# A change to a kernel

A Trainium2 kernel in raw Bass. Each change is traced through the code before it is run; then its result is given, and at the end why.

## The inputs

From the reference program:

~~~python
kernel_name = 'mk_gnn_resnorm_d2_gnn_r8_f3c02a'
~~~

The reference program's inputs, by name, type and shape:

~~~text
x: float32 [1250, 768]
src: int32 [40000]
dst: int32 [40000]
edge_type_3: int32 [40000]
node_type_3: int32 [1250]
L0_gnn_W_fc: float32 [64, 64]
L0_gnn_attn_l: float32 [12, 64]
L0_gnn_attn_r: float32 [12, 64]
L0_gnn_W_res: float32 [64, 64]
L1_gnn_node_emb: float32 [3, 128]
L1_gnn_w_rel1: float32 [3, 896, 896]
L1_gnn_w_root1: float32 [896, 896]
L1_gnn_b1: float32 [896]
L1_gnn_w_rel2: float32 [3, 896, 768]
L1_gnn_w_root2: float32 [896, 768]
L1_gnn_b2: float32 [768]
L1_gnn_w_rel3: float32 [3, 768, 768]
L1_gnn_w_root3: float32 [768, 768]
L1_gnn_b3: float32 [768]
~~~

## The kernel

This version passes the check below. Parts that the changes do not touch are left out, as marked.

~~~python
from contextlib import ExitStack
import concourse.bass as bass
from concourse import mybir
ALU = mybir.AluOpType
ACT = mybir.ActivationFunctionType
AX = mybir.AxisListType
F32 = mybir.dt.float32
F32R = mybir.dt.float32r
BF16 = mybir.dt.bfloat16
FP16 = mybir.dt.float16
I32 = mybir.dt.int32
U16 = mybir.dt.uint16
N = 1250
T = 125
NT = N // T
E = 40000
CH = 125
NCH = E // CH
CG = 4
# ... lines 20 to 22 left out
EJ = NCH // EQ
R = 3
# ... lines 25 to 27 left out
KEY = R * WD
BANK = NT // 2
MAGIC = 12582912.0
EXACT = 4096.0
H = 12
HD = 64
D = H * HD
KX = D // 128
D1 = D + 128
SLOPE = 0.2
EPS = 1e-5
# ... lines 39 to 41 left out
def count_matrices(nc, io, dram, csum, nbr, score_cols, ident):
    with ExitStack() as ctx:
        sb = lambda name, shape, dt: ctx.enter_context(nc.sbuf_tensor(name, shape, dt))
        ps = lambda name, shape, dt: ctx.enter_context(nc.psum_tensor(name, shape, dt))
        sem = lambda name: ctx.enter_context(nc.semaphore(name))
# ... lines 47 to 68 left out
        stage = sb("ct_stage", [T + 1, 2, R, NT, T], F32)
# ... lines 70 to 79 left out
        res = sb("res_tile", [T, 2, D // 2], F32)
        rows = sb("score_rows", [2 * H, T], F32)
# ... lines 82 to 93 left out
        half = sem("csum_half"); summed = sem("summed"); turned_c = sem("turned_c"); tp_free = sem("tp_free")
# ... lines 95 to 105 left out
        block = ctx.enter_context(nc.Block())
        @block.sync
        def _(sp):
# ... lines 109 to 151 left out
        def _(pool):
            nc.gpsimd.memset(u[:], 0.0).then_inc(cleared, 1)
            nc.gpsimd.memset(wresT[:], 0.0).then_inc(cleared, 1)
            nc.gpsimd.iota(iota_rem[:], [[1, T], [0, REM_B]], channel_multiplier=0, allow_small_or_imprecise_dtypes=True).then_inc(consts, 1)
            nc.gpsimd.iota(iota_key[:], [[R * N, NT], [N, R], [1, WD]], channel_multiplier=0, allow_small_or_imprecise_dtypes=True).then_inc(consts, 1)
            nc.gpsimd.iota(minus_w[:], [[-WD, NW]], channel_multiplier=0, allow_small_or_imprecise_dtypes=True).then_inc(consts, 1)
            nc.gpsimd.iota(num[:, 0], [[1, NRUN]], base=1, channel_multiplier=0, allow_small_or_imprecise_dtypes=True).then_inc(consts, 1)
            nc.gpsimd.iota(num[:, 1], [[-1, NRUN]], base=NRUN, channel_multiplier=0, allow_small_or_imprecise_dtypes=True).then_inc(consts, 1)
            nc.gpsimd.iota(wst[:], [[WD - 1, 2]], channel_multiplier=WD, allow_small_or_imprecise_dtypes=True).then_inc(consts, 1)
            nc.gpsimd.memset(oh_rem[:, T], 1.0).then_inc(consts, 1)
            nc.gpsimd.memset(nob[:], NOEDGE).then_inc(consts, 1)
            nc.gpsimd.memset(zero[:], 0.0).then_inc(consts, 1)
            with pool.Fori(0, NT // 2) as tt:
                for b in range(2):
                    tile_staged(pool, tt, b)
                    g = tt * 2 + b
                    pool.wait_ge(csum_kept, g)
                    pool.wait_ge(turned_c, g)
                    nc.gpsimd.tensor_tensor(csf[:], stage[0:T, b, 0], stage[0:T, b, 1], ALU.add).then_inc(half, 1)
                    pool.wait_ge(half, g + 1)
                    nc.gpsimd.tensor_tensor(csf[:], csf[:], stage[0:T, b, 2], ALU.add).then_inc(summed, 1)
        @block.vector
        def _(dve):
# ... lines 175 to 199 left out
            for b in range(2):
                q = slice(b * HD, (b + 1) * HD)
                uq = u[q].rearrange("p k c -> p (k c)")
                for m in range(2):
                    at = m * H + b
# ... lines 205 to 262 left out
        def _(act):
# ... lines 264 to 268 left out
            def keep_products(g):
                act.wait_ge(proj_done, g + 1)
                act.wait_ge(proj_out, g * 32)
                at = score_cols[:, :, bass.ds(g, 1), :]
# ... lines 273 to 312 left out
        def _(pe):
            pe.wait_ge(keyed, 2)
            for m, ed in enumerate((rem[:], key[:])):
                for q in range(EQ):
                    ins = nc.tensor.transpose(tp[0:CH, m, q * EJ:(q + 1) * EJ], ed[:, q], ident[0:EJ, 0:EJ])
# ... lines 318 to 320 left out
            nc.tensor.transpose(sc[:, 1, 0:HD], wres2[:].rearrange("e b d -> e (b d)"),
                                ident[0:HD, 0:HD]).then_inc(small_turned, 1)
# ... lines 323 to 334 left out
            def window(tt, w):
                p = w % 2
                wi = tt * (2 * WT) + w
                lo, hi = run_range(pe, wi)
# ... lines 339 to 341 left out
                with pe.Fori(lo, hi) as q:
                    n = pe.snap(items)
                    for b in range(CG):
                        pe.wait_ge(oh_ready[b], n + 1)
                        for m in range(2):
                            ins = nc.tensor.matmul(win[:, p, m, 0:BANK * KEY], oh_rem[:, :, bass.ds(q * CG + b, 1)].rearrange("e s c -> e (s c)"),
                                                   oh_key[:, b, m * BANK * KEY:(m + 1) * BANK * KEY],
                                                   start=False, stop=False, skip_group_check=True)
                        ins.then_inc(oh_used[b], 1)
                    pe.reg_add(items, items, 1)
                zeros_onto(p, 1, False).then_inc(win_full[p], 1)
            def turn_x(g):
                pe.wait_ge(x_in, g * 16 + 16)
                if not (isinstance(g, int) and g == 0):
                    pe.wait_ge(tp_free, g * 3 - 3)
                for k in range(KX):
                    ins = nc.tensor.transpose(tp[:, k // 3, (k % 3) * T:(k % 3 + 1) * T],
                                              xs[:, k * 128:(k + 1) * 128], ident[0:T, 0:T])
                ins.then_inc(xt_turned, 1)
            def products(g):
# ... lines 362 to 368 left out
                for k in range(KX):
                    ins = nc.tensor.matmul(sc[0:2 * H, 1, 0:T], u[:, k], xT[:, k // 3, k % 3],
                                           start=k == 0, stop=k == KX - 1)
                ins.then_inc(proj_done, 1)
            def turn_sum(tt, b, last=False):
# ... lines 374 to 377 left out
                for s in range(NT):
                    ins = nc.tensor.transpose(tp[0:T, s // 4, (s % 4) * T:(s % 4 + 1) * T], csf[:, s],
                                              ident[0:T, 0:T])
                ins.then_inc(turned_c, 1)
# ... lines 382 to 390 left out
            with pe.Fori(0, NT // 2 - 1) as tt:
# ... lines 392 to 398 left out
def identity(nc, ident):
    with nc.semaphore("id_zero") as id_zero, nc.semaphore("id_done") as id_done, nc.Block() as block:
        @block.gpsimd
        def _(pool):
            nc.gpsimd.memset(ident[:], 0.0).then_inc(id_zero, 1)
# ... lines 404 to 410 stand in the diff
        a1 = sb("a1_all", [T, 2, N], F32)
# ... lines 412 to 418 stand in the diff
        block = ctx.enter_context(nc.Block())
        @block.sync
        def _(sp):
            sp.dma_start(rows[:, 0], dram["scores"][1]).then_inc(a2_in, 16)
            for h in range(H):
                if h >= 2:
# ... lines 425 to 440 stand in the diff
                    nc.vector.tensor_tensor_reduce(junk[:, t % 2], a1[:, h % 2], nbr[:, t], 1.0, -3e38,
                                                   ALU.subtract, ALU.max, tops[:, t, h:h + 1]).then_inc(maxed, 1)
            dve.wait_ge(turned, 1)
            for m, k in enumerate((4, 4, 2)):
                nc.vector.tensor_copy(rows[:, 1, m * 4 * T:(m * 4 + k) * T], pm[0:H, m, 0:k * T]).then_inc(dv, 1)
            dve.wait_ge(dv, 3)
            dve.wait_ge(a2_in, 16)
            nc.vector.tensor_tensor(rows[:, 2], rows[:, 0], rows[:, 1], ALU.add).then_inc(dv, 1)
            dve.wait_ge(dv, 4)
            nc.vector.scalar_tensor_tensor(out=rows[:, 1], in0=rows[:, 2], scalar=SLOPE, in1=rows[:, 2],
                                           op0=ALU.mult, op1=ALU.max).then_inc(dv, 1)
            dve.wait_ge(dv, 5)
            nc.vector.tensor_tensor(rows[:, 2], rows[:, 0], rows[:, 1], ALU.subtract)
            nc.vector.scalar_tensor_tensor(out=rows[:, 3], in0=rows[:, 0], scalar=SLOPE, in1=rows[:, 1],
# ... lines 455 to 460 stand in the diff
            ins.then_inc(turned, 1)
def attention_sum(nc, io, dram, x, res, score_cols, csum, ident):
    with ExitStack() as ctx:
        sb = lambda name, shape, dt: ctx.enter_context(nc.sbuf_tensor(name, shape, dt))
        ps = lambda name, shape, dt: ctx.enter_context(nc.psum_tensor(name, shape, dt))
        sem = lambda name: ctx.enter_context(nc.semaphore(name))
        uv = sb("uv", [T, 2, 2, N], F32)
        ex = sb("ex", [T, 2, 2, N], F32)
        pw = sb("pw", [T, 2, N], F32)
        xh = sb("xh", [T, 2, NT, HD + 1], F32)
        oT = sb("oT", [HD + 1, N], F32)
# ... lines 472 to 484 left out
        block = ctx.enter_context(nc.Block())
        @block.sync
        def _(sp):
            sp.dma_start(wfc[:], io["L0_gnn_W_fc"]).then_inc(w_in, 16)
            with sp.Fori(0, H // 2) as hh:
                for b in range(2):
                    sp.wait_ge(uv_used[b], hh)
                    for m in range(2):
                        sp.dma_start(uv[:, b, m], dram["uv"][m, bass.ds(hh * 2 + b, 1), :].to_broadcast([T, N])
                                     ).then_inc(uv_in[b], 16)
        @block.gpsimd
        def _(pool):
            nc.gpsimd.memset(wfcT[:], 0.0).then_inc(w_clear, 1)
            nc.gpsimd.memset(xh[:], 1.0).then_inc(w_clear, 1)
            pool.wait_ge(w_clear, 2)
            with pool.Fori(0, H // 2) as hh:
                for b in range(2):
                    pool.wait_ge(o_full[b], hh)
                    nc.gpsimd.tensor_copy(xh[:, b, :, 0:HD], x[:, :, bass.ds((hh * 2 + b) * HD, HD)]
                                          ).then_inc(xh_ready[b], 1)
        @block.scalar
        def _(act):
            def keep_sum(hh, b):
                act.wait_ge(o_full[b], hh + 1)
                act.wait_ge(f_full, hh * 2 + b)
                for c, (o, w) in enumerate(ROWS):
                    nc.scalar.copy(oT[:, o:o + w], po[:, b, c, 0:w]).then_inc(o_kept, 1)
            def head(hh, b, before=None):
                act.wait_ge(uv_in[b], hh * 32 + 32)
                for s in range(NT):
                    if s == 2 and before:
                        keep_sum(*before)
                    act.wait_ge(p_ready, (hh * 2 + b) * NT + s - (s > 0 or b > 0))
                    for m in range(2):
                        ins = nc.scalar.activation(ex[:, s % 2, m], uv[:, b, m], ACT.Exp,
                                                   bias=score_cols[:, m, s, bass.ds(hh * 2 + b, 1)])
                        ins.then_inc(e_ready, 1)
                nc.scalar.drain().then_inc(uv_used[b], 1)
            run_heads(act, head, keep_sum)
        @block.vector
        def _(dve):
# ... lines 526 to 529 left out
            def divide(hh, b):
# ... lines 531 to 535 left out
                nc.vector.reciprocal(rden[:], den[:]).then_inc(dn, 1)
                dve.wait_ge(dn, g * 2 + 2)
                for t in range(NT):
                    at = res[:, t, bass.ds(g * HD, HD)]
                    nc.vector.scalar_tensor_tensor(out=at, in0=sums[:, t // 5, t % 5, 0:HD],
                                                   scalar=rden[:, t // 5, t % 5:t % 5 + 1], in1=at,
                                                   op0=ALU.mult, op1=ALU.add).then_inc(f_used, 1)
            def head(hh, b, before=None):
                for s in range(NT):
# ... lines 545 to 551 left out
                    nc.vector.scalar_tensor_tensor(out=pw[:, s % 2], in0=ex[:, s % 2, 0], scalar=CAP, in1=csum[:, s, :],
                                                   op0=ALU.min, op1=ALU.mult).then_inc(p_ready, 1)
            run_heads(dve, head, divide)
        @block.tensor
        def _(pe):
            pe.wait_ge(w_in, 16)
            nc.tensor.transpose(pf[0:HD, 0, 0:HD], wfc[:], ident[0:HD, 0:HD]).then_inc(w_turned, 1)
            pe.wait_ge(w_kept, 2)
            def turn(hh, b):
                g = hh * 2 + b
                pe.wait_ge(o_kept, g * 3 + 3)
                pe.wait_ge(f_used, g * NT)
                for t in range(NT):
                    ins = nc.tensor.matmul(pf[:, t // 5, (t % 5) * (HD + 1):(t % 5 + 1) * (HD + 1)],
                                           oT[:, t * T:(t + 1) * T], wfcT[:], start=True, stop=True)
                ins.then_inc(f_full, 1)
            def head(hh, b, before=None):
                pe.wait_ge(xh_ready[b], hh + 1)
                for s in range(NT):
                    if s == 4 and before:
                        turn(*before)
                    pe.wait_ge(p_ready, (hh * 2 + b) * NT + s + 1)
                    for c, (o, w) in enumerate(ROWS):
                        ins = nc.tensor.matmul(po[:, b, c, 0:w], xh[:, b, s, :], pw[:, s % 2, o:o + w],
                                               start=s == 0, stop=s == NT - 1)
                    ins.then_inc(p_used, 1)
                pe.drain().then_inc(o_full[b], 1)
            run_heads(pe, head, turn)
def run_heads(eng, head, after):
    head(0, 0)
    with eng.Fori(0, H // 2 - 1) as hh:
        head(hh, 1, (hh, 0))
# ... lines 584 to 700 stand in the diff
        self.typed = n == 0
        self.KT = din // 128
        self.S = NG * self.KT
        self.fills = [(self.KT + 1) // 2, self.KT // 2]
        self.before = before
        self.steps = before.steps + (R + 1) * before.S if before else 0
# ... lines 707 to 723 stand in the diff
        ct_in = [sem(f"ct_in{b}") for b in range(3)]
# ... lines 725 to 730 stand in the diff
            def load(L, q, src, k):
                sp.wait_ge(w_lo_done, L.weights + q * L.KT + k - (k > 0))
                sp.dma_start(w_raw[:, k % 2, 0:L.dout], src).then_inc(w_in[k % 2], 16)
            for L in PLANS:
                w_root, w_rel = io[f"L1_gnn_w_root{L.n + 1}"], io[f"L1_gnn_w_rel{L.n + 1}"]
                if L.before:
                    sp.wait_ge(out_done, L.before.outs + NT)
                sp.dma_start(bc[:, 0:L.dout], io[f"L1_gnn_b{L.n + 1}"].rearrange("(a n) -> a n", a=1)
                             .to_broadcast([T, L.dout])).then_inc(bias_in, 16)
                for k in range(L.KT):
                    load(L, 0, w_root[k * 128:(k + 1) * 128, :], k)
# ... lines 742 to 749 stand in the diff
                        pool.wait_ge(agg_done, L.steps + (r * NG + (3, 4, NG + 1, NG + 2, NG)[g]) * L.KT)
                        pool.dma_start(ct[:, CT_SLOT[g]].bitcast(F32),
                                       dram["ct"][bass.ds(r, 1), g].rearrange("a (s p) d -> (a p) s d", p=T)
# ... lines 753 to 763 stand in the diff
                    fill = (L.n * R + r) * CT_USES[slot] + (g // 2 if slot < 2 else 0)
                    pe.wait_ge(ct_in[slot], (fill + 1) * 16)
                f = slice(k * 128, (k + 1) * 128)
                typed = L.typed and k == L.KT - 1
                rows = R if typed else 128
                left = (lambda s: [hot[:, s]]) if typed else (lambda s: [h_hi[:, s, f], h_lo[:, s, f]])
                if r is None:
                    pairs = [(h, identr[:, j]) for j in range(2) for h in left(2 * g + j)]
                else:
                    pairs = [(h, ct[:, CT_SLOT[g], s]) for s in range(NT) for h in left(s)]
                for i, (a, b) in enumerate(pairs):
                    if not exact:
                        a, b = f32(a), f32(b)
                    ins = nc.tensor.matmul(pa[0:rows, n % 2, 0:GP], a, b, start=i == 0, stop=i == len(pairs) - 1)
                ins.then_inc(agg_done, 1)
            def product(L, q, n, r, exact):
                g, k = divmod(n, L.KT)
                typed = L.typed and k == L.KT - 1
                if g == 0 and typed:
                    b = k % 2
                    pe.wait_ge(w_in[b], (L.filled[b] + q * L.fills[b] + k // 2 + 1) * 16)
                    if r is not None:
                        pe.wait_ge(w_lo_done, L.weights + q * L.KT)
                    for c in range(2):
                        ins = nc.tensor.matmul(pw[:, c, 0:L.half], embT[:], w_raw[:, b, c * L.half:(c + 1) * L.half],
                                               start=True, stop=True)
                    ins.then_inc(emb_w, 1)
# ... lines 791 to 806 stand in the diff
            def sweep(L, q, r=None, exact=True):
                aggregate(L, q, 0, r, exact)
                for n in range(L.S):
                    if n + 1 < L.S:
                        aggregate(L, q, n + 1, r, exact)
                    product(L, q, n, r, exact)
            big = pe.alloc_register("big_counts")
            pe.reg_load(big, many[0:1, 0:1])
            for L in PLANS:
                sweep(L, 0)
                with pe.Fori(0, R) as r:
                    with pe.If_eq(big, 0):
                        sweep(L, r + 1, r)
                    with pe.Else():
# ... lines 821 to 834 stand in the diff
                        b = k % 2
                        if root and L.before:
                            P = L.before
                            act.wait_ge(prod_done, L.steps - P.KT + min(k, P.KT - 1) + 1)
                        if not root:
                            act.wait_ge(prod_done, L.steps + (q * NG - 1) * L.KT + k + 1)
                        if L.typed and k == L.KT - 1:
                            act.wait_ge(emb_w, q + 1)
                            nc.scalar.copy(w_hi[0:R, k, 0:L.dout].rearrange("p (c n) -> p c n", c=2),
                                           pw[:, :, 0:L.half]).then_inc(w_hi_done, 1)
# ... lines 845 to 871 stand in the diff
                    t = 2 * g + j
                    at = acc[:, t, 0:L.dout].rearrange("p (c n) -> p c n", c=2)
# ... lines 874 to 887 stand in the diff
                        dve.wait_ge(w_hi_done, L.weights + q * L.KT + k + 1)
                        if L.typed and k == L.KT - 1:
                            halves = lambda ap: ap.rearrange("p (c n) -> p c n", c=2)
                            nc.vector.tensor_tensor(halves(w_lo[0:R, k, 0:L.dout]), pw[:, :, 0:L.half],
                                                    halves(w_hi[0:R, k, 0:L.dout].bitcast(F32)),
                                                    ALU.subtract).then_inc(w_lo_done, 1)
# ... lines 894 to 903 stand in the diff
                                            g_hi[0:rows, n % 3].bitcast(F32), ALU.subtract).then_inc(lo_done, 1)
                    if k == 0 and g > 0:
                        output(L, q, g - 1, r)
# ... lines 907 to 954 stand in the diff
def kernel(**inputs):
    import numpy as np
    import concourse.bacc as bacc
    from concourse.bass_utils import run_bass_kernel_spmd
    nc = bacc.Bacc("TRN2", target_bir_lowering=False, num_devices=1)
    arrays = {f"in_{n}_dram": np.ascontiguousarray(inputs[n]) for n in _INS}
    io = {n: nc.dram_tensor(f"in_{n}_dram", arrays[f"in_{n}_dram"].shape,
                            mybir.dt.from_np(arrays[f"in_{n}_dram"].dtype), kind="ExternalInput").ap() for n in _INS}
    out = nc.dram_tensor("out_0_dram", (N, D), F32, kind="ExternalOutput").ap()
    build(nc, io, out)
    return run_bass_kernel_spmd(nc, [arrays], core_ids=[0]).results[0]["out_0_dram"]
~~~

## The check

Each version is built for the chip and then run in the instruction-level simulator with its race detector on. The run must end, and the outputs must be finite and agree with the reference within bounds. A version can fail by a data race, a semaphore race, a deadlock, NaN or inf, wrong values, a read of memory that it has not written, or a refusal by the build. The simulator fills memory that was never written with NaN and refuses most reads of bytes that still belong to an earlier tile. The race detector takes semaphore waits and drains, with what follows from them, as order. Queue order serves between TensorE's matmuls and transposes, except in the row-tile case below; on another engine it does not order a compute instruction's write after an earlier compute instruction's read, whatever the distance. It also counts as data races, when nothing orders them, two engines on one PSUM bank and 32-partition quadrant, reads included; two matmuls from different row tiles of one tiling mode into one bank and quadrant; and two Pool instructions in which different Q7 cores both read or both write the same 16 partitions, the cores being counted from each operand's start partition. A wait on an engine's compute instruction covers its earlier compute instructions. Most reads of SBUF or PSUM bytes last written under another tensor's name are refused, padding included.

## Change 1, to the kernel above

~~~diff
--- before.py
+++ after.py
@@ -404,7 +404,8 @@
             pool.wait_ge(id_zero, 1)
             nc.gpsimd.affine_select(out=ident[:], in_=ident[:], compare_op=ALU.not_equal, fill=1.0, base=0,
                                     pattern=[[-1, 128]], channel_multiplier=1).then_inc(id_done, 1)
-def attention_maxima(nc, io, dram, x, res, nbr, ident):
+def attention_maxima(nc, io, dram, x, res, nbr, node, ident):
+    identr, inv, hot, embT, many = node
     with ExitStack() as ctx:
         sb = lambda name, shape, dt: ctx.enter_context(nc.sbuf_tensor(name, shape, dt))
         sem = lambda name: ctx.enter_context(nc.semaphore(name))
@@ -412,7 +413,18 @@
         junk = sb("junk", [T, 2, N], F32)
         tops = sb("tops", [T, NT, H], F32)
         rows = sb("rows_b2", [H, 4, N], F32)
+        nt = sb("nt", [T, NT], I32)
+        ntf = sb("ntf", [T, NT], F32)
+        kind = sb("kind", [T, NT, R], F32)
+        emb = sb("emb", [R, 128], F32)
+        part = sb("deg_part", [NT * R, NT, T], F32)
+        deg = sb("deg", [NT * R, T], F32)
+        top_col = sb("top_col", [T, 1], F32)
+        top = sb("top", [1, 1], F32)
         pm = ctx.enter_context(nc.psum_tensor("pm", [128, 3, 512], F32))
+        pd = ctx.enter_context(nc.psum_tensor("pdeg", [128, 512], F32))
+        small_in = sem("small_in"); kinds = sem("kinds"); dc = sem("dv_c0"); deg_sum = sem("deg_sum")
+        deg_turned = sem("deg_turned"); most_in = sem("most_in")
         a1_in = [sem(f"a1_in{b}") for b in range(2)]
         maxed = sem("maxed"); x_in = sem("x_in_b2")
         a2_in = sem("a2_in"); turned = sem("tops_turned"); dv = sem("dv_b2"); uv_out = sem("uv_out")
@@ -425,16 +437,45 @@
                     sp.wait_ge(maxed, (h - 1) * NT)
                 sp.dma_start(a1[:, h % 2], dram["scores"][0, h:h + 1, :].to_broadcast([T, N])).then_inc(a1_in[h % 2], 16)
                 if h == 1:
+                    with nc.allow_non_contiguous_dma(reason="1250 numbers"):
+                        sp.dma_start(nt[:], io["node_type_3"].rearrange("(t p) -> p t", p=T)).then_inc(small_in, 16)
+                    sp.dma_start(emb[:], io["L1_gnn_node_emb"]).then_inc(small_in, 16)
+                    sp.dma_start(part[:], dram["deg"].rearrange("t (r s d) -> (t r) s d", r=R, s=NT)).then_inc(small_in, 16)
                     sp.dma_start(x, io["x"].rearrange("(t p) f -> p t f", p=T)).then_inc(x_in, 16)
-                    sp.dma_start(res[:], dram["res"].rearrange("(t p) f -> p t f", p=T)).then_inc(x_in, 16)
+                    sp.dma_start(res, dram["res"].rearrange("(t p) f -> p t f", p=T)).then_inc(x_in, 16)
             sp.wait_ge(x_in, 32)
             sp.wait_ge(dv, 6)
             sp.dma_start(dram["uv"].rearrange("m h n -> h m n"), rows[:, 2:4]).then_inc(uv_out, 16)
             sp.wait_ge(uv_out, 16)
+        @block.gpsimd
+        def _(pool):
+            nc.gpsimd.iota(kind[:], [[0, NT], [1, R]], channel_multiplier=0, allow_small_or_imprecise_dtypes=True).then_inc(kinds, 1)
+        def node_tables(dve):
+            dve.wait_ge(small_in, 48)
+            dve.wait_ge(kinds, 1)
+            nc.vector.tensor_copy(ntf[:], nt[:]).then_inc(dc, 1)
+            dve.wait_ge(dc, 1)
+            nc.vector.tensor_tensor(hot[:], kind[:], ntf[:, :, None].to_broadcast([T, NT, R]), ALU.is_equal)
+            nc.vector.tensor_reduce(deg[:], part[:].rearrange("q s d -> q d s"), AX.X, ALU.add).then_inc(deg_sum, 1)
+            for j in range(2):
+                nc.vector.tensor_copy(identr[:, j, j * T:(j + 1) * T], ident[0:T, 0:T])
+                nc.vector.tensor_scalar(identr[:, j, (1 - j) * T:(2 - j) * T], ident[0:T, 0:T], 0.0, None, ALU.mult)
+            dve.wait_ge(deg_turned, 1)
+            nc.vector.tensor_copy(embT[:], pd[:, 64:64 + R])
+            nc.vector.tensor_scalar(inv[:], pd[0:T, 0:NT * R], 1.0, None, ALU.max).then_inc(dc, 1)
+            nc.vector.tensor_reduce(top_col[:], pd[0:T, 0:NT * R], AX.X, ALU.max).then_inc(most_in, 1)
+            dve.wait_ge(dc, 2)
+            nc.vector.reciprocal(inv[:], inv[:])
+            dve.wait_ge(deg_turned, 2)
+            nc.vector.tensor_reduce(top[:], pd[0:1, 128:128 + T], AX.X, ALU.max).then_inc(dc, 1)
+            dve.wait_ge(dc, 3)
+            nc.vector.tensor_scalar(many[:], top[:], EXACT, None, ALU.is_gt)
         @block.vector
         def _(dve):
             for h in range(H):
                 dve.wait_ge(a1_in[h % 2], (h // 2 + 1) * 16)
+                if h == 1:
+                    node_tables(dve)
                 for t in range(NT):
                     if h or t >= 2:
                         dve.wait_ge(maxed, h * NT + t - 1)
@@ -455,6 +496,12 @@
                                            op0=ALU.mult, op1=ALU.subtract).then_inc(dv, 1)
         @block.tensor
         def _(pe):
+            pe.wait_ge(small_in, 48)
+            nc.tensor.transpose(pd[:, 64:64 + R], emb[:], ident[0:R, 0:R])
+            pe.wait_ge(deg_sum, 1)
+            nc.tensor.transpose(pd[0:T, 0:NT * R], deg[:], ident[0:NT * R, 0:NT * R]).then_inc(deg_turned, 1)
+            pe.wait_ge(most_in, 1)
+            nc.tensor.transpose(pd[0:1, 128:128 + T], top_col[:], ident[0:T, 0:T]).then_inc(deg_turned, 1)
             pe.wait_ge(maxed, H * NT)
             for t in range(NT):
                 ins = nc.tensor.transpose(pm[0:H, t // 4, (t % 4) * T:(t % 4 + 1) * T], tops[:, t, :], ident[0:T, 0:T])
@@ -584,117 +631,10 @@
         head(hh + 1, 0, (hh, 1))
     head(H // 2 - 1, 1, (H // 2 - 1, 0))
     after(H // 2 - 1, 1)
-def norm_tiles(nc, x, res, dram, name):
-    with ExitStack() as ctx:
-        sb = lambda n, shape, dt: ctx.enter_context(nc.sbuf_tensor(n + name, shape, dt))
-        sem = lambda n: ctx.enter_context(nc.semaphore(n + name))
-        st = sb("st", [T, NT, 2, 6], F32)
-        mv = sb("mv", [T, NT, 2], F32)
-        ve = sb("ve", [T, 3, NT], F32)
-        added = sem("ln_added"); stats = sem("ln_stats"); aggr = sem("ln_aggr"); ve_s = sem("ln_ve")
-        rooted = sem("ln_rooted"); normed = sem("ln_normed"); out_s = sem("ln_out")
-        block = ctx.enter_context(nc.Block())
-        @block.vector
-        def _(dve):
-            for t in range(NT):
-                nc.vector.scalar_tensor_tensor(out=x[:, t], in0=res[:, t, 0:D], scalar=0.0, in1=x[:, t],
-                                               op0=ALU.max, op1=ALU.add).then_inc(added, 1)
-            for t in range(NT):
-                dve.wait_ge(added, t + 1)
-                for m in range(2):
-                    nc.vector.bn_stats(st[:, t, m], x[:, t, m * 384:(m + 1) * 384]).then_inc(stats, 1)
-            for t in range(NT):
-                dve.wait_ge(stats, 2 * t + 2)
-                nc.vector.bn_aggr(mv[:, t], st[:, t]).then_inc(aggr, 1)
-            dve.wait_ge(aggr, NT)
-            nc.vector.tensor_scalar(ve[:, 0], mv[:, :, 1], EPS, None, ALU.add).then_inc(ve_s, 1)
-            dve.wait_ge(rooted, 1)
-            nc.vector.reciprocal(ve[:, 2], ve[:, 1]).then_inc(ve_s, 1)
-            dve.wait_ge(ve_s, 2)
-            for t in range(NT):
-                nc.vector.tensor_scalar(x[:, t], x[:, t], mv[:, t, 0:1], ve[:, 2, t:t + 1], ALU.subtract,
-                                        ALU.mult).then_inc(normed, 1)
-        @block.scalar
-        def _(act):
-            act.wait_ge(ve_s, 1)
-            nc.scalar.activation(ve[:, 1], ve[:, 0], ACT.Sqrt).then_inc(rooted, 1)
-        @block.sync
-        def _(sp):
-            for t in range(NT):
-                sp.wait_ge(normed, t + 1)
-                sp.dma_start(dram[t * T:(t + 1) * T, :], x[:, t]).then_inc(out_s, 16)
-            sp.wait_ge(out_s, 16 * NT)
 GP = 2 * T
 NG = N // GP
 CT_SLOT = [0, 1, 0, 1, 2]
 CT_USES = [2, 2, 1]
-def node_state(nc, io, dram, h_hi, h_lo, acc, hot, embT, identr, inv, many, ident):
-    with ExitStack() as ctx:
-        sb = lambda name, shape, dt: ctx.enter_context(nc.sbuf_tensor(name, shape, dt))
-        sem = lambda name: ctx.enter_context(nc.semaphore(name))
-        nt = sb("nt", [T, NT], I32)
-        ntf = sb("ntf", [T, NT], F32)
-        kind = sb("kind", [T, NT, R], F32)
-        emb = sb("emb", [R, 128], F32)
-        part = sb("deg_part", [NT * R, NT, T], F32)
-        deg = sb("deg", [NT * R, T], F32)
-        top_col = sb("top_col", [T, 1], F32)
-        top = sb("top", [1, 1], F32)
-        pd = ctx.enter_context(nc.psum_tensor("pdeg", [128, 512], F32))
-        small_in = sem("small_in"); x_in = [sem(f"x1_in{b}") for b in range(2)]; kinds = sem("kinds")
-        dv = sem("dv_c0"); deg_sum = sem("deg_sum"); deg_turned = sem("deg_turned"); most_in = sem("most_in")
-        hi = sem("hi_c0"); lo = sem("lo_c0")
-        block = ctx.enter_context(nc.Block())
-        @block.sync
-        def _(sp):
-            with nc.allow_non_contiguous_dma(reason="1250 numbers"):
-                sp.dma_start(nt[:], io["node_type_3"].rearrange("(t p) -> p t", p=T)).then_inc(small_in, 16)
-            sp.dma_start(emb[:], io["L1_gnn_node_emb"]).then_inc(small_in, 16)
-            sp.dma_start(part[:], dram["deg"].rearrange("t (r s d) -> (t r) s d", r=R, s=NT)).then_inc(small_in, 16)
-            for b in range(2):
-                sp.dma_start(acc[:, b * 5:b * 5 + 5, 0:D],
-                             dram["x1"][b * 5 * T:(b + 1) * 5 * T, :].rearrange("(t p) f -> p t f", p=T)).then_inc(x_in[b], 16)
-        @block.gpsimd
-        def _(pool):
-            nc.gpsimd.iota(kind[:], [[0, NT], [1, R]], channel_multiplier=0, allow_small_or_imprecise_dtypes=True).then_inc(kinds, 1)
-        @block.tensor
-        def _(pe):
-            pe.wait_ge(small_in, 48)
-            nc.tensor.transpose(pd[:, 64:64 + R], emb[:], ident[0:R, 0:R])
-            pe.wait_ge(deg_sum, 1)
-            nc.tensor.transpose(pd[0:T, 0:NT * R], deg[:], ident[0:NT * R, 0:NT * R]).then_inc(deg_turned, 1)
-            pe.wait_ge(most_in, 1)
-            nc.tensor.transpose(pd[0:1, 128:128 + T], top_col[:], ident[0:T, 0:T]).then_inc(deg_turned, 1)
-        @block.vector
-        def _(dve):
-            dve.wait_ge(small_in, 48)
-            dve.wait_ge(kinds, 1)
-            nc.vector.tensor_copy(ntf[:], nt[:]).then_inc(dv, 1)
-            dve.wait_ge(dv, 1)
-            nc.vector.tensor_tensor(hot[:], kind[:], ntf[:, :, None].to_broadcast([T, NT, R]), ALU.is_equal)
-            nc.vector.tensor_reduce(deg[:], part[:].rearrange("q s d -> q d s"), AX.X, ALU.add).then_inc(deg_sum, 1)
-            dve.wait_ge(deg_turned, 1)
-            nc.vector.tensor_copy(embT[:], pd[:, 64:64 + R])
-            nc.vector.tensor_scalar(inv[:], pd[0:T, 0:NT * R], 1.0, None, ALU.max).then_inc(dv, 1)
-            nc.vector.tensor_reduce(top_col[:], pd[0:T, 0:NT * R], AX.X, ALU.max).then_inc(most_in, 1)
-            dve.wait_ge(dv, 2)
-            nc.vector.reciprocal(inv[:], inv[:]).then_inc(dv, 1)
-            for j in range(2):
-                nc.vector.tensor_copy(identr[:, j, j * T:(j + 1) * T], ident[0:T, 0:T])
-                nc.vector.tensor_scalar(identr[:, j, (1 - j) * T:(2 - j) * T], ident[0:T, 0:T], 0.0, None, ALU.mult)
-            dve.wait_ge(deg_turned, 2)
-            nc.vector.tensor_reduce(top[:], pd[0:1, 128:128 + T], AX.X, ALU.max).then_inc(dv, 1)
-            dve.wait_ge(dv, 4)
-            nc.vector.tensor_scalar(many[:], top[:], EXACT, None, ALU.is_gt)
-            for t in range(NT):
-                dve.wait_ge(hi, t + 1)
-                nc.vector.tensor_tensor(h_lo[:, t, 0:D], acc[:, t, 0:D], h_hi[:, t, 0:D].bitcast(F32),
-                                        ALU.subtract).then_inc(lo, 1)
-        @block.scalar
-        def _(act):
-            for t in range(NT):
-                act.wait_ge(x_in[t // 5], 16)
-                nc.scalar.copy(h_hi[:, t, 0:D], acc[:, t, 0:D]).then_inc(hi, 1)
 class Plan:
     def __init__(self, n, din, dout, before=None):
         self.n, self.dout, self.half = n, dout, dout // 2
@@ -707,17 +647,22 @@
         self.weights = before.weights + (R + 1) * before.KT if before else 0
         self.filled = [before.filled[b] + (R + 1) * before.fills[b] if before else 0 for b in range(2)]
         self.outs = n * (R + 1) * NT
-        self.turned = (n - 1) * NT
+        self.turned = n * NT
 PLANS = []
 for _n, (_din, _dout) in enumerate(((D1, D1), (D1, D), (D, D))):
     PLANS.append(Plan(_n, _din, _dout, PLANS[-1] if PLANS else None))
-def rgcn_layers(nc, io, dram, bufs):
-    h_hi, h_lo, hot, embT, acc, w_hi, w_lo, w_raw, g_hi, g_lo, ct, bc, identr, inv, many = bufs
+def rgcn_layers(nc, io, dram, out, bufs):
+    f32 = lambda ap: ap.bitcast(F32)
+    h_hi, h_lo, hot, embT, acc, w_hi, w_lo, w_raw, g_hi, g_lo, ct, bc, identr, inv, many, res, back = bufs
     with ExitStack() as ctx:
         sem = lambda name: ctx.enter_context(nc.semaphore(name))
         pa = ctx.enter_context(nc.psum_tensor("pa", [128, 2, 512], F32))
-        pp = ctx.enter_context(nc.psum_tensor("pp", [T, 2, 2, 512], F32))
-        pw = ctx.enter_context(nc.psum_tensor("emb_w_sum", [R, 2, 512], F32))
+        pp = ctx.enter_context(nc.psum_tensor("pp", [T, 3, 2, 512], F32))
+        pw = pp[0:R, 2]
+        sb = lambda name, shape: ctx.enter_context(nc.sbuf_tensor(name, shape, F32))
+        st = sb("norm_stats", [T, 2, 2, 6])
+        mv = sb("norm_mean_var", [T, 2, 2])
+        ve = sb("norm_var_eps", [T, 3, 2])
         bias_in = sem("bias_in")
         w_in = [sem(f"w_raw_in{b}") for b in range(2)]
         w_hi_done = sem("w_hi_done"); w_lo_done = sem("w_lo_done"); emb_w = sem("emb_w")
@@ -725,6 +670,8 @@
         agg_done = sem("agg_done"); hi_done = sem("g_hi_done"); lo_done = sem("g_lo_done")
         prod_done = sem("prod_done"); out_done = sem("out_done")
         h_hi_done = sem("h_hi_done"); h_lo_done = sem("h_lo_done")
+        norm_dv = sem("norm_dv"); rooted = sem("norm_rooted"); normed = sem("normed"); x1_out = [sem(f"x1_out{b}") for b in range(2)]
+        back_in = sem("x1_back"); out_out = sem("out_out")
         block = ctx.enter_context(nc.Block())
         @block.sync
         def _(sp):
@@ -742,8 +689,27 @@
                 with sp.Fori(0, R) as r:
                     for k in range(L.KT):
                         load(L, r + 1, w_rel[bass.ds(r, 1), k * 128:(k + 1) * 128, :].rearrange("a p n -> (a p) n"), k)
+            sp.wait_ge(prod_done, PLANS[2].steps)
+            for b in range(2):
+                sp.wait_ge(x1_out[b], 32 * ((NG + 1 - b) // 2))
+            for g in range(NG):
+                sp.wait_ge(out_out, 32 * g)
+                for j in range(2):
+                    t = 2 * g + j
+                    sp.dma_start(back[j], dram["x1"][t * T:(t + 1) * T, :]).then_inc(back_in, 16)
+                for j in range(2):
+                    t = 2 * g + j
+                    sp.wait_ge(normed, NT + t + 1)
+                    sp.dma_start(out[t * T:(t + 1) * T, :], back[j]).then_inc(out_out, 16)
+            sp.wait_ge(out_out, 16 * NT)
         @block.gpsimd
         def _(pool):
+            for g in range(NG):
+                if g >= 2:
+                    pool.wait_ge(x1_out[g % 2], 32 * (g // 2))
+                for t in range(2 * g, 2 * g + 2):
+                    pool.wait_ge(normed, t + 1)
+                    pool.dma_start(dram["x1"][t * T:(t + 1) * T, :], acc[:, t, 0:D]).then_inc(x1_out[g % 2], 16)
             for L in PLANS:
                 with pool.Fori(0, R) as r:
                     for g in range(NG):
@@ -753,11 +719,10 @@
                                        ).then_inc(ct_in[CT_SLOT[g]], 16)
         @block.tensor
         def _(pe):
-            f32 = lambda ap: ap.bitcast(F32)
             def aggregate(L, q, n, r, exact):
                 g, k = divmod(n, L.KT)
                 pe.wait_ge(lo_done, L.steps + q * L.S + n - (n > 0))
-                if r is None and k == 0 and L.before:
+                if r is None and k == 0:
                     pe.wait_ge(h_lo_done, L.turned + 2 * g + 2)
                 if r is not None and k == 0:
                     slot = CT_SLOT[g]
@@ -791,16 +756,17 @@
                 pe.wait_ge(lo_done, L.steps + q * L.S + n + 1)
                 if g == 0:
                     pe.wait_ge(w_lo_done, L.weights + q * L.KT + k + 1)
-                if k == 0:
-                    pe.wait_ge(out_done, L.outs + (q * NG + g) * 2)
                 rows = R if typed else 128
                 parts = [(g_hi, w_hi), (g_hi, w_lo), (g_lo, w_hi)]
                 if typed and exact:
                     parts.pop()
                 for j in range(2):
+                    t = 2 * g + j
+                    if k == 0:
+                        pe.wait_ge(out_done, L.outs + q * NT + (t - 2 if t > 2 else 0))
                     for i, (gm, wm) in enumerate(parts):
                         for c in range(2):
-                            ins = nc.tensor.matmul(pp[:, j, c, 0:L.half], gm[0:rows, n % 3, j * T:(j + 1) * T],
+                            ins = nc.tensor.matmul(pp[:, t % 3, c, 0:L.half], gm[0:rows, n % 3, j * T:(j + 1) * T],
                                                    wm[0:rows, k, c * L.half:(c + 1) * L.half],
                                                    start=k == 0 and i == 0, stop=k == L.KT - 1 and i == len(parts) - 1)
                 ins.then_inc(prod_done, 1)
@@ -821,14 +787,20 @@
                         sweep(L, r + 1, r, False)
         @block.scalar
         def _(act):
+            def root_of_variance(i):
+                act.wait_ge(norm_dv, i * 10 + 9)
+                nc.scalar.activation(ve[:, 1], ve[:, 0], ACT.Sqrt).then_inc(rooted, 1)
             def turn(L, g):
                 for t in range(2 * g, 2 * g + 2):
-                    act.wait_ge(agg_done, L.steps)
-                    act.wait_ge(out_done, L.outs - NT + t + 1)
-                    nc.scalar.activation(h_hi[:, t, 0:L.before.dout], acc[:, t, 0:L.before.dout],
-                                         ACT.Relu).then_inc(h_hi_done, 1)
-            def sweep(L, q):
-                root = isinstance(q, int)
+                    if L.before:
+                        act.wait_ge(agg_done, L.steps)
+                        act.wait_ge(out_done, L.outs - NT + t + 1)
+                        nc.scalar.activation(h_hi[:, t, 0:L.before.dout], acc[:, t, 0:L.before.dout],
+                                             ACT.Relu).then_inc(h_hi_done, 1)
+                    else:
+                        act.wait_ge(normed, t + 1)
+                        nc.scalar.copy(h_hi[:, t, 0:D], acc[:, t, 0:D]).then_inc(h_hi_done, 1)
+            def sweep(L, q, root=False, final=False):
                 for n in range(L.S):
                     g, k = divmod(n, L.KT)
                     if g == 0:
@@ -845,27 +817,73 @@
                         else:
                             act.wait_ge(w_in[b], (L.filled[b] + q * L.fills[b] + k // 2 + 1) * 16)
                             nc.scalar.copy(w_hi[:, k, 0:L.dout], w_raw[:, b, 0:L.dout]).then_inc(w_hi_done, 1)
-                    if root and L.before and k == 0 and g == 0:
+                    if root and n == 0:
+                        if not L.before:
+                            root_of_variance(0)
                         turn(L, 0)
-                    if root and L.before and k == 2 and g + 1 < NG:
-                        turn(L, g + 1)
+                    if root and g + 1 < NG:
+                        if not L.before and k == 4:
+                            root_of_variance(g + 1)
+                        if k == (2 if L.before else 5):
+                            turn(L, g + 1)
+                    if final and g and k == 4:
+                        root_of_variance(NG + g - 1)
                     rows = R if L.typed and k == L.KT - 1 else 128
                     act.wait_ge(agg_done, L.steps + q * L.S + n + 1)
                     act.wait_ge(prod_done, L.steps + q * L.S + (n - 2 if n >= 3 else 0))
                     nc.scalar.copy(g_hi[0:rows, n % 3], pa[0:rows, n % 2, 0:GP]).then_inc(hi_done, 1)
             for L in PLANS:
-                sweep(L, 0)
-                with act.Fori(0, R) as r:
+                sweep(L, 0, root=True)
+                final = L is PLANS[-1]
+                with act.Fori(0, R - final) as r:
                     sweep(L, r + 1)
+                if final:
+                    sweep(L, R, final=True)
+                    root_of_variance(2 * NG - 1)
         @block.vector
         def _(dve):
+            def normalize(i, stage, tiles, more):
+                c = i * 10
+                if stage < 2:
+                    j = stage
+                    nc.vector.scalar_tensor_tensor(out=tiles[j], in0=more[j], scalar=0.0, in1=tiles[j],
+                                                   op0=ALU.max, op1=ALU.add).then_inc(norm_dv, 1)
+                    dve.wait_ge(norm_dv, c + j * 3 + 1)
+                    for m in range(2):
+                        nc.vector.bn_stats(st[:, j, m], tiles[j][:, m * 384:(m + 1) * 384]).then_inc(norm_dv, 1)
+                elif stage == 2:
+                    dve.wait_ge(norm_dv, c + 6)
+                    for j in range(2):
+                        nc.vector.bn_aggr(mv[:, j], st[:, j]).then_inc(norm_dv, 1)
+                    dve.wait_ge(norm_dv, c + 8)
+                    nc.vector.tensor_scalar(ve[:, 0], mv[:, :, 1], EPS, None, ALU.add).then_inc(norm_dv, 1)
+                else:
+                    dve.wait_ge(rooted, i + 1)
+                    nc.vector.reciprocal(ve[:, 2], ve[:, 1]).then_inc(norm_dv, 1)
+                    dve.wait_ge(norm_dv, c + 10)
+                    for j in range(2):
+                        nc.vector.tensor_scalar(tiles[j], tiles[j], mv[:, j, 0:1], ve[:, 2, j:j + 1],
+                                                ALU.subtract, ALU.mult).then_inc(normed, 1)
+            def first_norm(g, stage):
+                at = range(2 * g, 2 * g + 2)
+                normalize(g, stage, [acc[:, t, 0:D] for t in at], [res[:, t] for t in at])
+            def last_norm(g, stage):
+                if stage == 0:
+                    dve.wait_ge(back_in, 32 * (g + 1))
+                if stage < 2:
+                    dve.wait_ge(out_done, PLANS[-1].outs + R * NT + 2 * g + stage + 1)
+                normalize(NG + g, stage, back, [acc[:, t, 0:D] for t in range(2 * g, 2 * g + 2)])
             def turn(L, g):
                 for t in range(2 * g, 2 * g + 2):
                     dve.wait_ge(h_hi_done, L.turned + t + 1)
-                    P = L.before
-                    nc.vector.scalar_tensor_tensor(out=h_lo[:, t, 0:P.dout], in0=acc[:, t, 0:P.dout], scalar=0.0,
-                                                   in1=h_hi[:, t, 0:P.dout].bitcast(F32), op0=ALU.max,
-                                                   op1=ALU.subtract).then_inc(h_lo_done, 1)
+                    if L.before:
+                        P = L.before
+                        nc.vector.scalar_tensor_tensor(out=h_lo[:, t, 0:P.dout], in0=acc[:, t, 0:P.dout], scalar=0.0,
+                                                       in1=f32(h_hi[:, t, 0:P.dout]), op0=ALU.max,
+                                                       op1=ALU.subtract).then_inc(h_lo_done, 1)
+                    else:
+                        nc.vector.tensor_tensor(h_lo[:, t, 0:D], acc[:, t, 0:D], f32(h_hi[:, t, 0:D]),
+                                                ALU.subtract).then_inc(h_lo_done, 1)
             def output(L, q, g, r):
                 dve.wait_ge(prod_done, L.steps + (q * NG + g + 1) * L.KT)
                 for j in range(2):
@@ -874,14 +892,16 @@
                     if r is None:
                         if j == 0 and g == 0:
                             dve.wait_ge(bias_in, 16 * (L.n + 1))
-                        nc.vector.tensor_tensor(at, pp[:, j, :, 0:L.half],
+                        if not L.before:
+                            dve.wait_ge(x1_out[g % 2], 32 * (g // 2 + 1))
+                        nc.vector.tensor_tensor(at, pp[:, t % 3, :, 0:L.half],
                                                 bc[:, 0:L.dout].rearrange("p (c n) -> p c n", c=2),
                                                 ALU.add).then_inc(out_done, 1)
                     else:
-                        nc.vector.scalar_tensor_tensor(out=at, in0=pp[:, j, :, 0:L.half],
+                        nc.vector.scalar_tensor_tensor(out=at, in0=pp[:, t % 3, :, 0:L.half],
                                                        scalar=inv[:, bass.ds(r + t * R, 1)],
                                                        in1=at, op0=ALU.mult, op1=ALU.add).then_inc(out_done, 1)
-            def sweep(L, q, r=None):
+            def sweep(L, q, r=None, final=False):
                 for n in range(L.S):
                     g, k = divmod(n, L.KT)
                     if g == 0:
@@ -894,10 +914,18 @@
                         else:
                             nc.vector.tensor_tensor(w_lo[:, k, 0:L.dout], w_raw[:, k % 2, 0:L.dout],
                                                     w_hi[:, k, 0:L.dout].bitcast(F32), ALU.subtract).then_inc(w_lo_done, 1)
-                    if r is None and L.before and k == 0 and g == 0:
+                    if r is None and n == 0:
+                        if not L.before:
+                            for stage in range(4):
+                                first_norm(0, stage)
                         turn(L, 0)
-                    if r is None and L.before and k == 2 and g + 1 < NG:
-                        turn(L, g + 1)
+                    if r is None and g + 1 < NG:
+                        if not L.before and 1 <= k <= 4:
+                            first_norm(g + 1, k - 1)
+                        if k == (2 if L.before else 5):
+                            turn(L, g + 1)
+                    if final and g and 1 <= k <= 4:
+                        last_norm(g - 1, k - 1)
                     rows = R if L.typed and k == L.KT - 1 else 128
                     dve.wait_ge(hi_done, L.steps + q * L.S + n + 1)
                     nc.vector.tensor_tensor(g_lo[0:rows, n % 3], pa[0:rows, n % 2, 0:GP],
@@ -907,48 +935,48 @@
                 output(L, q, NG - 1, r)
             for L in PLANS:
                 sweep(L, 0)
-                with dve.Fori(0, R) as r:
+                final = L is PLANS[-1]
+                with dve.Fori(0, R - final) as r:
                     sweep(L, r + 1, r)
-def load_rows(nc, x, dram):
-    with nc.semaphore("x_back") as x_back, nc.Block() as block:
-        @block.sync
-        def _(sp):
-            sp.dma_start(x[:], dram.rearrange("(t p) f -> p t f", p=T)).then_inc(x_back, 16)
-            sp.wait_ge(x_back, 16)
+                if final:
+                    sweep(L, R, R - 1, final=True)
+                    for stage in range(4):
+                        last_norm(NG - 1, stage)
 def build(nc, io, out):
     dram = {name: nc.dram_tensor("s_" + name, list(shape), F32, kind="Internal").ap() for name, shape in {
         "ends": (2, NCH), "ct": (R, NG, N, GP), "deg": (NT, R * NT * T), "scores": (2, H, N), "uv": (2, H, N),
         "x1": (N, D),
         "res": (N, D)}.items()}
     sb = nc.sbuf_tensor
-    with sb("ident", [128, 128], F32) as ident:
+    with ExitStack() as ctx:
+        t = lambda name, shape, dt=F32: ctx.enter_context(sb(name, shape, dt))
+        ident = t("ident", [128, 128])
         identity(nc, ident)
-        with (sb("csum", [T, NT, N], U16) as csum, sb("nbr", [T, NT, N], BF16) as nbr,
-              sb("score_cols", [T, 2, NT, H], F32) as score_cols):
-            count_matrices(nc, io, dram, csum, nbr, score_cols, ident)
-            with sb("x", [T, NT, D], F32) as x_all, sb("res", [T, NT, D], F32) as res:
-                x = x_all[:]
-                attention_maxima(nc, io, dram, x, res, nbr, ident)
-                attention_sum(nc, io, dram, x, res, score_cols, csum, ident)
-                norm_tiles(nc, x, res, dram["x1"], "_1")
-        with sb("acc", [T, NT, D1], F32) as acc:
-            with ExitStack() as ctx:
-                t = lambda name, shape, dt=F32: ctx.enter_context(nc.sbuf_tensor(name, shape, dt))
-                h_hi = t("h_hi", [T, NT, D1], F32R)
-                h_lo = t("h_lo", [T, NT, D1], F32R)
-                identr = t("identr", [T, 2, GP], F32R)
-                inv = t("inv", [T, NT * R])
-                hot = t("hot", [T, NT, R], F32R)
-                embT = t("embT", [128, R])
-                many = t("many", [1, 1], I32)
-                node_state(nc, io, dram, h_hi, h_lo, acc, hot, embT, identr, inv, many, ident)
-                rgcn_layers(nc, io, dram, (
-                    h_hi, h_lo, hot, embT, acc, t("w_hi", [128, D1 // 128, D1], F32R), t("w_lo", [128, D1 // 128, D1], F32R),
-                    t("w_raw", [128, 2, D1]), t("g_hi", [128, 3, GP], F32R), t("g_lo", [128, 3, GP], F32R),
-                    t("ct_in", [T, 3, NT, GP], F32R), t("bias_rows", [T, D1]), identr, inv, many))
-            with sb("x1", [T, NT, D], F32) as x1:
-                load_rows(nc, x1, dram["x1"])
-                norm_tiles(nc, x1, acc, out, "_2")
+        with sb("csum", [128, 2 * D1 * D1 // 128], U16) as c, sb("nbr", [128, 2 * D1 * D1 // 128], BF16) as m:
+            csum, nbr = (a[0:T, 0:NT * N].rearrange("p (t n) -> p t n", t=NT) for a in (c, m))
+        with (sb("under_hi", [128, D // 128, D1], F32), sb("back0", [128, D1], F32) as back0,
+              sb("under_lo", [128, D // 128, D1], F32), sb("back1", [128, D1], F32) as back1):
+            back = [b[0:T, 0:D] for b in (back0, back1)]
+        w_hi = t("w_hi", [128, D1 // 128, D1], F32R)
+        w_lo = t("w_lo", [128, D1 // 128, D1], F32R)
+        score_cols = t("score_cols", [T, 2, NT, H])
+        count_matrices(nc, io, dram, csum, nbr, score_cols, ident)
+        acc = t("acc", [T, NT, D1])
+        with sb("res", [T, NT, D1], F32) as res_place:
+            res = res_place[:, :, 0:D]
+        h_lo = t("h_lo", [T, NT, D1], F32R)
+        identr = t("identr", [T, 2, GP], F32R)
+        inv = t("inv", [T, NT * R])
+        hot = t("hot", [T, NT, R], F32R)
+        embT = t("embT", [128, R])
+        many = t("many", [1, 1], I32)
+        x = acc[:, :, 0:D]
+        attention_maxima(nc, io, dram, x, res, nbr, (identr, inv, hot, embT, many), ident)
+        attention_sum(nc, io, dram, x, res, score_cols, csum, ident)
+        rgcn_layers(nc, io, dram, out, (
+            t("h_hi", [T, NT, D1], F32R), h_lo, hot, embT, acc, w_hi, w_lo,
+            t("w_raw", [128, 2, D1]), t("g_hi", [128, 3, GP], F32R), t("g_lo", [128, 3, GP], F32R),
+            t("ct_in", [T, 3, NT, GP], F32R), t("bias_rows", [T, D1]), identr, inv, many, res, back))
 _INS = ["x", "src", "dst", "edge_type_3", "node_type_3", "L0_gnn_W_fc", "L0_gnn_attn_l", "L0_gnn_attn_r",
         "L0_gnn_W_res", "L1_gnn_node_emb", "L1_gnn_w_rel1", "L1_gnn_w_root1", "L1_gnn_b1", "L1_gnn_w_rel2",
         "L1_gnn_w_root2", "L1_gnn_b2", "L1_gnn_w_rel3", "L1_gnn_w_root3", "L1_gnn_b3"]
~~~

### Trace

1. Hunks in order.
   - `attention_maxima` takes `node`; gains SBUF `nt`…`top`, PSUM `pd` and semaphores `small_in`, `kinds`, `dc`, `deg_sum`, `deg_turned`, `most_in`.
   - SP gains three small loads; Pool an iota; DVE `node_tables` at h == 1; PE three transposes.
   - `norm_tiles`, `node_state` and `load_rows` are removed.
   - `Plan.turned` becomes n*NT. `pp` grows to three slots, `pw = pp[0:R, 2]`; `st`, `mv`, `ve` and the norm semaphores are added.
   - SP reads x1 back into `back` and writes `out`; Pool stores x1 from `acc`.
   - PE waits `h_lo_done` in every layer and uses `pp[:, t % 3]`.
   - ACT and DVE interleave both norms; L2's last sweep is peeled.
   - `build` overlays csum/w_hi, nbr/w_lo, res/h_lo and back/w_hi,w_lo.

2. Node tables. Do the counts match? `small_in` gets 3×16 and both readers wait 48. `dc` goes 1 (ntf), 2 (inv), 3 (top), and the waits are 1, 2, 3. PE writes pd for emb and deg, increments `deg_turned`, then waits `most_in`. That increment sits on the last of three DVE reads of pd, so it covers the earlier two. DVE waits `deg_turned` 2 before reading `pd[0:1, 128:128 + T]`. No two engines meet in that bank. The in-place reciprocal follows `wait_ge(dc, 2)`. `many` is read by `reg_load` only after later blocks. No cycle exists: PE's pd work precedes its `maxed` wait. The loads of dram["deg"] come sooner than before; the lines that store it in `count_matrices` are left out.

3. Overlay bytes. csum is 2·896·896/128 = 12544 u16 = 25088 B; w_hi is 7·896·4 = 25088 B. The view uses 12500 columns. nbr lies under w_lo likewise. under_hi is 6·3584 = 21504 B, so back0 is exactly w_hi's k = 6 row, and back1 is w_lo's. `res_place` and h_lo are both 35840 B with pitch D1. Could csum be read after w_hi is written? csum's last printed reader is `attention_sum`, a block earlier than rgcn. Each name reads bytes written under its own name.

4. Space in rgcn, in bytes: ident 512, w_hi + w_lo 50176, score_cols 960, acc 35840, h_lo 35840, identr 2000, inv 120, hot 120, embT 12, many 4 make 125584. h_hi 35840, w_raw 7168, g_hi + g_lo 6000, ct 30000, bias 3584, st 96, mv 16, ve 24 bring it to 208312. The Trainium skill's SBUF page puts the usable size at about 208 KiB, 212992 B. Alignment of some twenty tensors to 32 B costs under 700 B. It fits. `attention_sum` has 125584 + 60200 for its printed buffers plus small ones, which is lower. PSUM has pa 2 + pp 6 = 8 banks.

5. Three-slot pp. Tile t reuses the slot of t-3, whose output is number t-2 of the sweep. The wait is `q * NT + (t - 2 if t > 2 else 0)`: t=3 waits 1, t=5 waits 3, t=9 waits 7. Can PE block? Before group g it needs at most 2g outputs, and DVE issues `output(g-1)` after g_lo of (g, k=0), waiting on PE only for products of g-1. t=5 needs output 3 from group 1, available at g=2, k=0. No cycle. For t = 0, 1, 2 the base q*NT means the whole previous sweep was read.

6. pw alias on slot 2. PE writes it at g=0, k=6, after product(0) waited out_done q*NT, so old t=8 is read. ACT reads after `emb_w`, DVE after `w_hi_done`. Is t=2's first matmul after both reads? product(n=6) waits `w_lo_done` weights+q*7+7, DVE's read, which follows ACT's; t=2 is at n=7. Only PE touches slots 0 and 1 meanwhile. Its `start` clears bits after the reads, harmlessly.

7. First norm counts. Each i adds 3+3+3+1 = 10 to `norm_dv`; waits c+1, c+4, c+6, c+8 and c+10 match, ACT waits c+9. i=0 runs at n=0: DVE stages 0–2, ACT sqrt, stage 3, ACT copy on `normed`, DVE turn on `h_hi_done`. Group 1: stages at k=1..4, sqrt at ACT k=4 (19 reached by DVE k=3), turns at k=5. PE's aggregate(7) waits h_lo_done 4, issued before g_lo of n=5. Last, group 4 during g=3. Weight copies precede the sqrt on ACT and, but for layer 0's k=6 copy, which waits `emb_w`, need only loads freed by w_lo. No cycle.

8. Scratch reuse on DVE, where queue order does not cover write-after-read. st: DVE waits c+8 after bn_aggr. ve[:,0]: waits `rooted`. ve[:,1]: ACT waits a later norm_dv. mv and ve[:,2] are read by the final tensor_scalar; does DVE ever wait on it? In layer 0 `h_hi_done` follows ACT's wait on `normed`. In the last norm `back_in` follows `out_out`, which follows SP's wait on `normed`. Ordered.

9. acc and res in layer 0. res[:, t] is read, then h_lo[:, t] written, after the c+1 or c+4 wait. `turn(g)` touches only tiles already normed, so res of later groups survives. h_lo columns 768..895 are not read, since k=6 uses `hot`. acc tile t is overwritten by output after `x1_out`; ACT's read is covered by h_hi_done, DVE's own through h_lo_done, PE and prod_done.

10. x1 stores. Pool waits x1_out[0] 32 at g=2 and 64 at g=4, [1] 32 at g=3, so each count is met only by full pairs. DVE waits 32, 32, 64, 64, 96, and SP at the end 96 and 64. Pool's stores need only `normed`, never ct, so delaying its ct loads closes no loop.

11. Back buffers. SP waits prod_done `PLANS[2].steps`, all L1 products, before writing k=6; L2 has KT=6. g=0: loads give back_in 32, DVE reads at g=1, k=1, normed 12 at k=4, then out_out 32, then the next loads. DVE needs back_in 64 at g=2, k=1. Pairs never overlap on one semaphore. `last_norm` waits outs+30+2g+stage+1, matching the output just issued. The last, i=9: ACT waits 99, then DVE stage 3; out_out ends at 160.

12. Peeled sweep. ACT's `root` is now a parameter, so q=3 as an int stays non-root and keeps the prod_done wait. `Fori(0, R - final)` gives 2 trips plus one; PE still does 3. `bass.ds(r + t * R, 1)` takes integer 2. Layer `turned` values 0, 10, 20 match ten increments per layer.

13. Legality. DVE reads at most one PSUM input in each new operation; the new DMAs touch only SBUF and DRAM; x1 stores need no cast. bn_stats covers 384 columns. Every semaphore wait and overlay counted closes. The riskiest access is the back load over w_hi/w_lo row 6, closed by `sp.wait_ge(prod_done, PLANS[2].steps)`; next is the pw alias, closed by the w_lo_done wait. Remaining doubt lies in left-out lines of `count_matrices` and in use of views after their scope ended. The forecast is a pass.

Verdict before the run: it passes the check (chance of passing: 83 in 100).

### Result

The version passed the check.

## Why change 1 passed

A near version failed with a data race:

~~~text
RaceCondition: Single-core race (core 0)
READ(acc) without proper synchronization with prior op WRITE(acc) which is DVE instruction #1871, but this READ is only synchronized with DVE instructions through #1869.
Prior Instruction I-17407 : DVE TensorScalarPtr wait:S[prod_done]>=376 out=[dt.float32@acc_set:[[8960, 125], [1, 768]]] in=[dt.float32@pp_set:[[3072, 125], [512, 2], [1, 384]], dt.float32@inv_set+2:[[30, 125], [1, 1]], dt.float32@acc_set:[[8960, 125], [1, 768]]] op0=AluOpType.mult reverse0=False op1=AluOpType.add reverse1=False apply_transpose=False is_tensor_scalar_addr=False is_scalar_tensor_tensor=True is_tensor_tensor_scan=False negate_second_output=False  update:S[out_done]++1
[cut]
~~~

From that version to this one:

~~~diff
--- before.py
+++ after.py
@@ -871,4 +871,6 @@
                 if stage == 0:
                     dve.wait_ge(back_in, 32 * (g + 1))
+                if stage < 2:
+                    dve.wait_ge(out_done, PLANS[-1].outs + R * NT + 2 * g + stage + 1)
                 normalize(NG + g, stage, back, [acc[:, t, 0:D] for t in range(2 * g, 2 * g + 2)])
             def turn(L, g):
~~~

The easiest place to break was the last norm, now run inside L2's peeled sweep. `output` writes `acc` on DVE, and shortly afterwards `last_norm` reads the same tile on DVE as `more[j]`. In the earlier passing kernel, `norm_tiles` ran in a later block than the layers.

Here the guard is `dve.wait_ge(out_done, PLANS[-1].outs + R * NT + 2 * g + stage + 1)`. For g = 0, stage 0 that is 80 + 30 + 0 + 1 = 111, the increment of tile 0's final write.

The near version differs only by lacking these two lines. Its message names a DVE write of `acc` with `prod_done>=376`, which is 280 + 16·6, and `inv_set+2`, which is r = 2, t = 0. The reader is not printed; it is likely `last_norm(0, 0)` at g = 1, k = 1. There only tile 1's output stands between the write and the read in the printed lines, and `back_in` says nothing about DVE's own write.

The deciding rule is that queue order on DVE does not order a read after a write. The message shows it, and the Trainium skill's VectorE page says the pipeline DRAIN does not make such a read safe. That page also measured one intervening op removing the staleness, so harm on a chip from the near version is not run and unclear.

The trace in hindsight. The forecast was right. Step 11 decided it: it recounts the wait as "outs+30+2g+stage+1, matching the output just issued", though it never says that without it the read of `acc` would be unordered. Step 8 treats only write-after-read on DVE.

Step 10 is false in "Pool's stores need only `normed`": for g = 2, 3 and 4 they also wait on `x1_out[g % 2]` for 32, 32 and 64. Those waits are on Pool's own earlier stores, so no cycle follows.

The pass settles, for the simulator, the doubt of step 13 about views used after their scope ended and about the left-out lines of `count_matrices`, on which step 2 also rested.

To carry over. When a later block's work is merged into a DVE stream that produces its input, check that each DVE read of a tile just written by DVE comes after a wait from which the completion of that exact write follows, or an explicit drain, beyond the waits for other operands such as `back_in`.
